# Macaron block: key-routed feed-forward layers around LoRA attention in float32

A Trainium2 kernel in raw Bass, and a series of changes to it. Each change is traced through the code, then its result is given.

The kernel runs a feed-forward block with product-key expert routing, LoRA-adapted projections, softmax attention, an output projection and a further feed-forward stage, with one program per engine and explicit semaphores. Attention goes through 4 iterations of 4 slots, which makes 16 groups of two heads. Each slot owns a `q_stack` and a `k_stack` whose rows 0:64 hold the high and low parts of q and k and whose row 64 adds the negated row maximum. The tensor engine computes the score maxima two groups ahead, the vector engine reduces them, and the scalar engine negates them, sends them by DMA into row 64 and takes the exponentials into `probs`. The value products gather in `mixed_ps`, are copied to `mixed`, turned into `turn_ps` and divided by their sums, and counting semaphores order every handover.

## The inputs

The reference program's inputs, by name, type and shape:

~~~text
L0_attn_x: float32 [2, 1024, 256]
L0_attn_Wq: float32 [256, 256]
L0_attn_bq: float32 [256]
L0_attn_Bq: float32 [16, 256]
L0_attn_Aq: float32 [256, 16]
L0_attn_Wk: float32 [256, 256]
L0_attn_bk: float32 [256]
L0_attn_Bk: float32 [16, 256]
L0_attn_Ak: float32 [256, 16]
L0_attn_Wv: float32 [256, 256]
L0_attn_bv: float32 [256]
L0_attn_Bv: float32 [16, 256]
L0_attn_Av: float32 [256, 16]
L0_attn_Wo: float32 [256, 256]
L0_attn_bo: float32 [256]
L0_attn_Bo: float32 [16, 256]
L0_attn_Ao: float32 [256, 16]
L0_ffn_W_q: float32 [256, 128]
L0_ffn_keys: float32 [2, 64, 64]
L0_ffn_down_embed: float32 [512, 256]
L0_ffn_up_embed: float32 [512, 256]
L0_ffn_gate_w: float32 [256, 1024]
L0_ffn_up_w: float32 [256, 1024]
L0_ffn_down_w: float32 [1024, 256]
~~~

## The kernel

This version passes the check below. Parts that the changes do not touch are left out, as marked.

~~~python
from contextlib import ExitStack
import concourse.bass as bass
from concourse import mybir
F32 = mybir.dt.float32
F32R = mybir.dt.float32r
ALU = mybir.AluOpType
ACT = mybir.ActivationFunctionType
AXIS_X = mybir.AxisListType.X
ds = bass.ds
P = 128
BATCH, SEQ, DIM = 2, 1024, 256
TOKENS = BATCH * SEQ
KT = DIM // P
TILES = TOKENS // P
JT = SEQ // P
CHUNK = 512
CHUNKS = TOKENS // CHUNK
CT = CHUNK // P
HEADS, HD, RANK = 16, 16, 16
LORA_SCALE = 8.0 / RANK
SCORE_SCALE = HD ** -0.5
INTER, EXPERTS, KEYS, RETRIEVAL, TOP = 1024, 512, 64, 128, 8
GRID_ROWS = EXPERTS // KEYS
FT = INTER // P
ET = EXPERTS // P
UNITS = FT + ET
EPS = 1e-5
FIRST = 2
# ... lines 29 to 62 left out
def norm_on_vector(v, n, x_sb, rows_evacuation=None):
# ... lines 64 to 80 left out
    with v.Fori(0, JT // 2) as pair:
# ... lines 82 to 93 left out
        if rows_evacuation is not None:
            for par in range(2):
                v.wait_ge(n.rows_done, j0 + par + 1 + FIRST)
                rows_evacuation(v, j0 + par, par)
def norm_on_gpsimd(pool, n, minus_half):
    pool.wait_ge(n.var_done, 7)
    pool.tensor_tensor(n.rstd[:, :], n.var[:, :], minus_half, ALU.pow).then_inc(n.rstd_done, 1)
def norm_on_tensor(pe, n, ident, rows_weights):
    pe.sem_inc(n.turned, FIRST)
    pe.sem_inc(n.rows_done, FIRST)
# ... lines 104 to 121 left out
def norm_on_scalar(act, n, rows_evacuation=None):
    with act.Fori(0, JT // 2) as pair:
        j0 = pair * 2
        for par in range(2):
            act.wait_ge(n.turned, j0 + par + 1 + FIRST)
            act.wait_ge(n.rows_done, j0 + par + 1)
            act.activation(n.full[:, par, :, :, :], n.turned_ps[:, par, :, :, :], ACT.Copy).then_inc(n.full_done, 1)
            act.activation(n.xhi[:, :, :, ds((j0 + par) * P, P)], n.turned_ps[:, par, :, :, :],
                           ACT.Copy).then_inc(n.hi_done, 1)
        if rows_evacuation is not None:
            for par in range(2):
                act.wait_ge(n.rows_done, j0 + par + 1 + FIRST)
                rows_evacuation(act, j0 + par, par)
def setup_block(nc, outer, sem, dram, keep):
    with ExitStack() as scope:
        def sb(name, shape, dt):
            return scope.enter_context(nc.sbuf_tensor(name, shape, dt))
        wq_rows = sb("wq_rows", [RETRIEVAL // 2, 2, DIM], F32)
        keys_sb = sb("keys_sb", [RETRIEVAL // 2, 2, KEYS], F32)
        fold_ps = scope.enter_context(nc.psum_tensor("fold_ps", [P, KT, 2, 2, KEYS], F32))
# ... lines 142 to 144 left out
        @block.sync
        def _(sp):
            sp.dma_start(wq_rows[:, :, :], dram["retrieval_t"].rearrange("(h d) x -> d h x", h=2)).then_inc(wq_in, 16)
            sp.dma_start(keys_sb[:, :, :], dram["keys"].rearrange("t d k -> d t k")).then_inc(keys_in, 16)
            x_tiles = dram["x"].rearrange("(t p) d -> p t d", p=P)
            for c in range(CHUNKS):
                sp.dma_start(keep["x"][:, c * CT:(c + 1) * CT, :], x_tiles[:, c * CT:(c + 1) * CT, :]
                             ).then_inc(keep["x_in"], 16)
        @block.gpsimd
        def _(pool):
            pool.memset(keep["ident"][:, :], 0.0).then_inc(ident_zero, 1)
            pool.memset(keep["minus_half"][:, :], -0.5).then_inc(keep["ident_done"], 1)
            pool.wait_ge(ident_zero, 1)
            pool.affine_select(out=keep["ident"][:, :], in_=keep["ident"][:, :], compare_op=ALU.not_equal,
                               fill=1.0, base=0, pattern=[[-1, P]], channel_multiplier=1
                               ).then_inc(keep["ident_done"], 1)
        @block.tensor
        def _(pe):
            pe.wait_ge(wq_in, 16)
            pe.wait_ge(keys_in, 16)
            for half in range(2):
                for k in range(KT):
                    for t in range(2):
                        fold = pe.matmul(fold_ps[:, k, t, half, :], wq_rows[:, half, k * P:(k + 1) * P],
                                         keys_sb[:, t, :], start=True, stop=True)
            fold.then_inc(folded, 1)
        @block.vector
        def _(v):
            v.wait_ge(folded, 1)
            v.tensor_copy(keep["route_w"][:, :, :, :, :], fold_ps[:, :, :, :, :]).then_inc(fold_out, 1)
def ffn_block(nc, sem_of, dram, keep, layer):
# ... lines 176 to 178 left out
    with ExitStack() as scope:
        def sb(n, shape, dt):
            return scope.enter_context(nc.sbuf_tensor(f"{name}_{n}", shape, dt))
        def psum(n, shape, dt):
            return scope.enter_context(nc.psum_tensor(f"{name}_{n}", shape, dt))
# ... lines 184 to 224 left out
        with ExitStack() as norm_scope:
            def norm_sb(n, shape, dt):
                return norm_scope.enter_context(nc.sbuf_tensor(n, shape, dt))
            def norm_psum(n, shape, dt):
                return norm_scope.enter_context(nc.psum_tensor(n, shape, dt))
            stage = {w: norm_scope.enter_context(nc.sbuf_tensor(f"{name}_{w}_stage", [P, KT, n], F32))
# ... lines 231 to 233 left out
            @block.sync
            def _(sp):
                for w, _ in parts:
                    sp.dma_start(stage[w][:, :, :], dram[w].rearrange("(k p) f -> p k f", p=P)
                                 ).then_inc(part_in[w], 16)
                sp.dma_start(down[:, :, :], dram["down"].rearrange("(f p) d -> p f d", p=P)).then_inc(down_in, 16)
                sp.dma_start(up_embed[:, :, :], dram["up_embed"].rearrange("(f p) d -> p f d", p=P)
                             ).then_inc(up_embed_in, 16)
            @block.gpsimd
            def _(pool):
                norm_on_gpsimd(pool, n, keep["minus_half"][:, :])
            @block.tensor
            def _(pe):
                pe.wait_ge(keep["ident_done"], 2)
                norm_on_tensor(pe, n, ident[:, :],
                               lambda k, b: keep["route_w"][:, k, b, :, :].rearrange("p h k -> p (h k)"))
            @block.scalar
            def _(act):
                act.sem_inc(n.rows_out, FIRST)
                def routes_out(act, j, par):
                    act.activation(routes[:, j, :, :, :],
                                   n.rows_ps[:, par, 0:4 * KEYS].rearrange("p (b h k) -> p b h k", b=2, h=2),
                                   ACT.Copy).then_inc(n.rows_out, 1)
                norm_on_scalar(act, n, routes_out)
                for w, _ in parts:
                    act.wait_ge(part_in[w], 16)
                    act.activation(hi[w][:, :, :], stage[w][:, :, :], ACT.Copy).then_inc(part_hi, 1)
            @block.vector
            def _(v):
                v.sem_inc(n.lo_done, FIRST)
                if first:
                    v.wait_ge(keep["x_in"], 16 * CHUNKS)
                norm_on_vector(v, n, x_sb)
                for i, (w, _) in enumerate(parts):
                    v.wait_ge(part_hi, i + 1)
                    v.tensor_tensor(lo[w][:, :, :], stage[w][:, :, :], hi[w][:, :, :].bitcast(F32),
                                    ALU.subtract).then_inc(part_lo, 1)
# ... lines 271 to 275 left out
        SCORE_STEPS, SCALE_STEPS, MIX_STEPS = 11, 3, 4
# ... lines 277 to 280 left out
        def _(pe):
            pe.wait_ge(part_lo, len(parts))
            with pe.Fori(0, CHUNKS) as c:
                tokens = n.token_halves(c)
                for u in range(FT):
                    if u >= 2:
                        pe.wait_ge(hidden_done, c * UNITS + u - 1)
                    product3(pe, gate_ps[:, u % 2, :], weight("gate", u), tokens).then_inc(gate_ready, 1)
                    product3(pe, up_ps[:, u % 2, :], weight("up", u), tokens).then_inc(up_ready, 1)
                def expert_product(e):
                    pe.wait_ge(gated_done, c * UNITS + FT + e - 1)
                    product3(pe, gate_ps[:, e % 2, :], weight("down_embed", e), tokens).then_inc(gate_ready, 1)
                def turn_mix(e):
                    if e >= 2:
                        pe.wait_ge(hidden_done, c * UNITS + FT + e - 1)
                    for jh in range(4):
                        turn = pe.transpose(mix_ps[:, e % 2, jh * P:(jh + 1) * P],
                                            mix[:, jh // 2, jh % 2, e * P:(e + 1) * P], ident[:, :])
                    turn.then_inc(mix_turned, 1)
                expert_product(0)
                expert_product(1)
                pe.wait_ge(mixed, (c + 1) * 2 * MIX_STEPS)
                turn_mix(0)
                turn_mix(1)
                for e in range(2, ET):
                    expert_product(e)
                    turn_mix(e)
                pe.wait_ge(down_in, 16)
                pe.wait_ge(up_embed_in, 16)
                for tt in range(CT):
                    if tt >= 2:
                        pe.wait_ge(x_updated, c * CT + tt - 1)
                    for u in range(UNITS):
                        if tt == 0:
                            pe.wait_ge(hidden_done, c * UNITS + u + 1)
                        rhs = down[:, u, :] if u < FT else up_embed[:, u - FT, :]
                        out = pe.matmul(out_ps[:, tt % 2, 0:DIM], hidden[:, u, tt * P:(tt + 1) * P], rhs,
                                        start=(u == 0), stop=(u == UNITS - 1))
                    out.then_inc(out_ready, 1)
        @block.scalar
        def _(act):
            def fetch_routes(j, jp):
                act.activation(r[:, jp, :, :, :], routes[:, j, :, :, :], ACT.Copy).then_inc(route_in, 1)
            def route_exps(j, jp):
                act.wait_ge(scored, (j + 1) * SCORE_STEPS)
                act.activation(expo[:, jp, :, :, :], below[:, jp, :, :, :], ACT.Exp).then_inc(route_exp, 1)
                act.activation(top_exp[:, jp, :, :], top_below[:, jp, :, :], ACT.Exp).then_inc(route_exp, 1)
            def units(c):
                for u in range(UNITS):
                    act.wait_ge(gate_ready, c * UNITS + u + 1)
                    if u >= 2:
                        act.wait_ge(gated_done, c * UNITS + u - 1)
                    act.activation(tanh[:, u % 2, :], gate_ps[:, u % 2, :], ACT.Tanh, scale=0.5
                                   ).then_inc(tanh_done, 1)
            def route(c):
                for jp in range(2):
                    fetch_routes(c * 2 + jp, jp)
                for jp in range(2):
                    route_exps(c * 2 + jp, jp)
            route(0)
            with act.Fori(0, CHUNKS - 1) as c:
                units(c)
                route(c + 1)
            units(CHUNKS - 1)
        @block.gpsimd
        def _(pool):
            with pool.Fori(0, JT // 2) as pair:
                j0 = pair * 2
                for jp in range(2):
                    pool.wait_ge(scaled, (j0 + jp + 1) * SCALE_STEPS)
                    for h in range(2):
                        row = row_exp[:, jp, h, :].unsqueeze(2).broadcast_to([P, GRID_ROWS, KEYS])
                        col = expo[:, jp, 1, h, :].unsqueeze(1).broadcast_to([P, GRID_ROWS, KEYS])
                        pool.tensor_tensor(grid[:, jp, h, :, :], row, col, ALU.mult).then_inc(grid_done, 1)
        @block.vector
        def _(v):
            def score(j, jp):
                def pair_sums(h):
                    v.tensor_tensor(sums[:, jp, h, :, :],
                                    r[:, jp, 0, h, 0:GRID_ROWS].unsqueeze(2).broadcast_to([P, GRID_ROWS, KEYS]),
                                    r[:, jp, 1, h, :].unsqueeze(1).broadcast_to([P, GRID_ROWS, KEYS]),
                                    ALU.add).then_inc(scored, 1)
                v.wait_ge(route_in, j + 1)
                pair_sums(0)
                for b in range(2):
                    for h in range(2):
                        v.max(best[:, jp, b, h, :], r[:, jp, b, h, :]).then_inc(scored, 1)
                v.wait_ge(scored, j * SCORE_STEPS + 5)
                v.tensor_tensor(pairs[:, jp, :, :, :],
                                best[:, jp, 0, :, :].unsqueeze(3).broadcast_to([P, 2, TOP, TOP]),
                                best[:, jp, 1, :, :].unsqueeze(2).broadcast_to([P, 2, TOP, TOP]),
                                ALU.add).then_inc(scored, 1)
                v.tensor_tensor(below[:, jp, :, :, :].rearrange("p b h k -> p (b h) k"),
                                r[:, jp, :, :, :].rearrange("p b h k -> p (b h) k"),
                                best[:, jp, :, :, 0:1].rearrange("p b h o -> p (b h) o").broadcast_to([P, 4, KEYS]),
                                ALU.subtract).then_inc(scored, 1)
                v.wait_ge(scored, j * SCORE_STEPS + 6)
                pair_sums(1)
                for h in range(2):
                    v.max(top[:, jp, h, :], pairs[:, jp, h, :, :]).then_inc(scored, 1)
                v.wait_ge(scored, j * SCORE_STEPS + 10)
                v.tensor_tensor(top_below[:, jp, :, :], top[:, jp, :, :],
                                top[:, jp, :, 0:1].broadcast_to([P, 2, TOP]), ALU.subtract).then_inc(scored, 1)
            def scale(j, jp):
                v.wait_ge(route_exp, (j + 1) * 2)
                v.reduce_sum(total[:, jp, :], top_exp[:, jp, :, :], axis=AXIS_X).then_inc(scaled, 1)
# ... lines 387 to 392 left out
            def blend(j, jp):
                v.wait_ge(grid_done, (j + 1) * 2)
                v.wait_ge(scored, (j + 1) * SCORE_STEPS)
                for h in range(2):
                    v.scalar_tensor_tensor(out=mix[:, jp, h, :],
# ... lines 398 to 400 left out
                                           op0=ALU.is_ge, op1=ALU.mult,
                                           accum_out=inside[:, jp, h:h + 1]).then_inc(mixed, 1)
                v.wait_ge(mixed, j * MIX_STEPS + 2)
                v.tensor_scalar(clipped[:, jp, :], inside[:, jp, :], -1.0, 1.0, ALU.mult, ALU.add).then_inc(mixed, 1)
                v.wait_ge(mixed, j * MIX_STEPS + 3)
                v.tensor_tensor(mix[:, jp, :, EXPERTS - 1], mix[:, jp, :, EXPERTS - 1], clipped[:, jp, :],
                                ALU.add).then_inc(mixed, 1)
            def gate_unit(c, u):
                v.wait_ge(tanh_done, c * UNITS + u + 1)
# ... lines 410 to 445 left out
        @block.sync
        def _(sp):
            if store:
                out_tiles = dram["out"].rearrange("(t p) d -> p t d", p=P)
                with sp.Fori(0, CHUNKS) as c:
                    sp.wait_ge(x_updated, (c + 1) * CT)
                    sp.dma_start(out_tiles[:, ds(c * CT, CT), :], x_sb[:, ds(c * CT, CT), :]).then_inc(stored, 16)
                sp.wait_ge(stored, CHUNKS * 16)
def project_block(nc, sem, dram, keep, attn):
    x_sb, ident = keep["x"], keep["ident"]
    with ExitStack() as scope:
        def sb(n, shape, dt):
            return scope.enter_context(nc.sbuf_tensor(f"proj_{n}", shape, dt))
        def psum(n, shape, dt):
            return scope.enter_context(nc.psum_tensor(f"proj_{n}", shape, dt))
# ... lines 461 to 483 left out
        @block.sync
        def _(sp):
            for p in "qkv":
                sp.dma_start(stage[p][:, :, :], dram[f"w{p}_t"].rearrange("(k p) o -> p k o", p=P)
                             ).then_inc(weights_in[p], 16)
                sp.dma_start(lora_b[p][:, :], dram[f"lora_b{p}"]).then_inc(weights_in[p], 16)
                sp.dma_start(lora_a[p][:, :], dram[f"lora_a{p}_t"]).then_inc(weights_in[p], 16)
            for p in wide:
                sp.dma_start(bias[p][:, :], dram[f"b{p}_columns"]).then_inc(bias_in, 16)
            sp.dma_start(bias_v[:, :], dram["bv"].partition_broadcast(P)).then_inc(bias_in, 16)
        @block.gpsimd
        def _(pool):
            norm_on_gpsimd(pool, n, keep["minus_half"][:, :])
        @block.tensor
        def _(pe):
            for i, p in enumerate("qkv"):
                pe.wait_ge(weights_in[p], 48)
                if i >= 2:
                    pe.wait_ge(whole_done, i - 1)
                for k in range(KT):
                    update = pe.matmul(update_ps[:, i % 2, k, :], lora_b[p][:, k * P:(k + 1) * P], lora_a[p][:, :],
                                       start=True, stop=True)
                update.then_inc(update_ready, 1)
            pe.wait_ge(whole_done, 3)
            norm_on_tensor(pe, n, ident[:, :], lambda k, b: w_v[:, k, :])
            pe.wait_ge(w_lo_done, len(wide))
            with pe.Fori(0, CHUNKS) as c:
                tokens = n.token_halves(c)
                for i, p in enumerate(wide):
                    for f in range(KT):
                        at = slice(f * P, (f + 1) * P)
                        pe.wait_ge(qk_lo_done, c * 4 + i * KT + f + 1)
                        product3(pe, qk_ps[:, f, :],
                                 [(w_hi[p][:, k, at], w_lo[p][:, k, at]) for k in range(KT)],
                                 tokens).then_inc(qk_ready, 1)
        @block.scalar
        def _(act):
            norm_on_scalar(act, n)
            act.wait_ge(whole_done, len(wide))
            for i, p in enumerate(wide):
                act.activation(w_hi[p][:, :, :], whole[p][:, :, :], ACT.Copy).then_inc(w_hi_done, 1)
            act.wait_ge(bias_in, 48)
            with act.Fori(0, CHUNKS) as c:
                for i, p in enumerate(wide):
                    for f in range(KT):
                        act.wait_ge(qk_ready, c * 4 + i * KT + f + 1)
                        act.activation(attn[f"{p}_hi"][:, f, ds(c * CHUNK, CHUNK)], qk_ps[:, f, :], ACT.Identity,
                                       bias=bias[p][:, f:f + 1]).then_inc(qk_hi_done, 1)
        @block.vector
        def _(v):
            v.sem_inc(n.lo_done, FIRST)
            v.sem_inc(n.rows_out, FIRST)
            v.sem_inc(qk_lo_done, FIRST)
            for i, p in enumerate("qkv"):
                v.wait_ge(update_ready, i + 1)
                v.scalar_tensor_tensor(out=whole[p][:, :, :], in0=update_ps[:, i % 2, :, :], scalar=LORA_SCALE,
                                       in1=stage[p][:, :, :], op0=ALU.mult, op1=ALU.add).then_inc(whole_done, 1)
            v.wait_ge(bias_in, 48)
            def v_rows_out(v, j, par):
                for b in range(BATCH):
                    out = attn["v"][:, :, b, j, :, :]
                    done = v.tensor_tensor(
                        out, n.rows_ps[:, par, b * DIM:(b + 1) * DIM].rearrange("p (f h d) -> p f h d", f=KT, d=HD),
                        bias_v[:, :].rearrange("p (f h d) -> p f h d", f=KT, d=HD), ALU.add)
                done.then_inc(n.rows_out, 1)
            norm_on_vector(v, n, x_sb, v_rows_out)
            for i, p in enumerate(wide):
                v.wait_ge(w_hi_done, i + 1)
                v.tensor_tensor(w_lo[p][:, :, :], whole[p][:, :, :], w_hi[p][:, :, :].bitcast(F32),
                                ALU.subtract).then_inc(w_lo_done, 1)
            with v.Fori(0, CHUNKS) as c:
                for i, p in enumerate(wide):
                    for f in range(KT):
                        v.wait_ge(qk_hi_done, c * 4 + i * KT + f + 1)
                        at = ds(c * CHUNK, CHUNK)
                        v.scalar_tensor_tensor(out=attn[f"{p}_lo"][:, f, at], in0=qk_ps[:, f, :],
                                               scalar=bias[p][:, f:f + 1], in1=attn[f"{p}_hi"][:, f, at].bitcast(F32),
                                               op0=ALU.add, op1=ALU.subtract).then_inc(qk_lo_done, 1)
def attention_block(nc, sem, attn):
    SLOTS, HALF = 4, SEQ // 2
    ITS = KT * BATCH
    KEY_TILES = SEQ // P
    STRIP = 32
    ROWS = 4 * HD
    MAXES = 2 * KEY_TILES * 2
    STACK_DMAS = 17
    STEPS = KEY_TILES * 2
    with ExitStack() as scope:
        def sb(n, shape, dt):
            return scope.enter_context(nc.sbuf_tensor(n, shape, dt))
        def psum(n, shape, dt):
            return scope.enter_context(nc.psum_tensor(n, shape, dt))
        q_stack = [sb(f"q_stack{s}", [P, 2, SEQ], F32R) for s in range(SLOTS)]
        k_stack = [sb(f"k_stack{s}", [P, 2, SEQ], F32R) for s in range(SLOTS)]
        values = [sb(f"values{s}", [P, KEY_TILES, 2, STRIP], F32) for s in range(SLOTS)]
        probs = sb("probs", [P, 2, 2, SEQ], F32)
        maxima = sb("maxima", [P, 2, MAXES // 2, 2], F32)
        maximum = sb("maximum", [P, 2, MAXES // 2], F32)
        max_rows = sb("max_rows", [MAXES // 2, 2, P], F32R)
        mixed = sb("mixed_t", [P, HALF], F32)
        inverse = sb("inverse_sum", [P, KEY_TILES // 2, 4], F32)
        score_ps = psum("score_ps", [P, 2, SEQ], F32)
        max_ps = psum("max_ps", [P, 2, HALF], F32)
        mixed_ps = psum("mixed_ps", [P, HALF], F32)
        turn_ps = psum("turn_ps", [P, KEY_TILES // 2, 4, STRIP], F32)
        stacks_in = [sem(f"stacks_in{s}") for s in range(SLOTS)]
        max_in = [sem(f"max_in{s}") for s in range(SLOTS)]
        ones_set = sem("ones_set")
        values_in = sem("values_in")
        tile_scored = sem("tile_scored")
        tile_max = sem("tile_max")
# ... lines 595 to 597 left out
        scores_ready = sem("scores_ready")
        probs_ready = sem("probs_ready")
        probs_used = sem("probs_used")
        mixed_out = sem("mixed_out")
        mixed_turned = [sem(f"mixed_turned{s}") for s in range(SLOTS)]
        inverted = sem("inverted")
        group_out = sem("group_out")
        block = scope.enter_context(nc.Block())
        @block.sync
        def _(sp):
            sp.wait_ge(ones_set, 5 * SLOTS)
            with sp.Fori(0, ITS) as it:
                for s in range(SLOTS):
                    sp.wait_ge(mixed_turned[s], it + 1)
                    for stack, parts in ((q_stack[s], ("q_hi", "q_hi", "q_lo", "q_lo")),
                                         (k_stack[s], ("k_hi", "k_lo", "k_hi", "k_lo"))):
                        for i, part in enumerate(parts):
                            source = attn[part][:, :, :].rearrange("p f n -> p (f n)")
                            for j in range(2):
                                at = s * 2 * HD + j * HD
                                sp.dma_start(stack[i * HD:(i + 1) * HD, j, :].bitcast(F32),
                                             source[at:at + HD, ds(it * SEQ, SEQ)].bitcast(F32)).then_inc(stacks_in[s], 16)
                    sp.dma_start(q_stack[s][ROWS:ROWS + 1, :, :].bitcast(F32),
                                 q_stack[s][ROWS + 1:ROWS + 2, :, :].bitcast(F32)).then_inc(stacks_in[s], 16)
        @block.gpsimd
        def _(pool):
            for s in range(SLOTS):
                pool.memset(values[s][:, :, :, :], 0.0).then_inc(ones_set, 1)
                pool.wait_ge(ones_set, 5 * s + 1)
                pool.memset(values[s][:, :, :, HD:HD + 1], 1.0).then_inc(ones_set, 1)
                pool.wait_ge(ones_set, 5 * s + 2)
                pool.memset(q_stack[s][ROWS:P, :, :].bitcast(F32), 0.0).then_inc(ones_set, 1)
                pool.wait_ge(ones_set, 5 * s + 3)
                pool.memset(k_stack[s][ROWS:P, :, :].bitcast(F32), 0.0).then_inc(ones_set, 1)
                pool.wait_ge(ones_set, 5 * s + 4)
                pool.memset(k_stack[s][ROWS:ROWS + 1, :, :].bitcast(F32), 1.0).then_inc(ones_set, 1)
                pool.wait_ge(ones_set, 5 * s + 5)
            by_group = attn["v"][:, :, :, :, :, :].rearrange("p f b j h d -> p (f b) j (h d)")
            with pool.Fori(0, ITS) as it:
                for s in range(SLOTS):
                    pool.wait_ge(mixed_turned[s], it + 1)
                    pool.tensor_copy(values[s][:, :, :, 0:HD],
                                     by_group[:, it, :, s * 2 * HD:(s + 1) * 2 * HD]
                                     .rearrange("p j (h d) -> p j h d", d=HD)).then_inc(values_in, 1)
        @block.tensor
        def _(pe):
            ident = attn["ident"]
            def max_scores(group, s, indices):
                for i in indices:
                    j, qt, half = i // 16, i // 2 % KEY_TILES, i % 2
                    if isinstance(group, int) and group * MAXES + i < 2:
                        pass
                    else:
                        pe.wait_ge(tile_max, group * MAXES + i - 1)
                    pe.matmul(max_ps[:, i % 2, :], q_stack[s][:, j, qt * P:(qt + 1) * P],
                              k_stack[s][:, j, half * HALF:(half + 1) * HALF], start=True, stop=True
                              ).then_inc(tile_scored, 1)
            def turn_group_max(count, par, groups_out):
                pe.wait_ge(group_max, count)
                pe.wait_ge(group_out, groups_out + 1)
                pe.transpose(turn_ps[0:MAXES // 2, :, :, :].rearrange("p a b c -> p (a b c)")[:, 0:P],
                             maximum[:, par, :], ident).then_inc(max_turned, 1)
            def slot(it, s, last):
                group = it * SLOTS + s
                ahead_slot, ahead_it = (s + 2) % SLOTS, it + (s + 2) // SLOTS
                has_ahead = not (last and s + 2 >= SLOTS)
                has_next = not (last and s + 1 >= SLOTS)
                def ahead(step):
                    if has_ahead:
                        max_scores(group + 2, ahead_slot, range(4 * step, 4 * step + 4))
                def score(kt):
                    for j in range(2):
                        n = kt * 2 + j
                        if n >= 2:
                            pe.wait_ge(probs_ready, group * STEPS + n - 1)
                        for half in range(2):
                            at = slice(half * HALF, (half + 1) * HALF)
                            mm = pe.matmul(score_ps[:, j, at], k_stack[s][:, j, kt * P:(kt + 1) * P],
                                           q_stack[s][:, j, at], start=True, stop=True)
                        mm.then_inc(scores_ready, 1)
                def mix(kt):
                    pe.wait_ge(probs_ready, group * STEPS + kt * 2 + 2)
                    if kt == 0:
                        pe.wait_ge(mixed_out, group + 1)
                        pe.wait_ge(values_in, group + 1)
                    for j in range(2):
                        for half in range(2):
                            strip = (j * 2 + half) * STRIP
                            mm = pe.matmul(mixed_ps[strip:strip + STRIP, :], values[s][:, kt, j, :],
                                           probs[:, kt % 2, j, half * HALF:(half + 1) * HALF],
                                           start=(kt == 0), stop=(kt == KEY_TILES - 1),
                                           tile_position=(0, strip))
                    mm.then_inc(probs_used, 1)
                pe.wait_ge(max_in[s], (it + 1) * 16)
                if has_ahead:
                    pe.wait_ge(stacks_in[ahead_slot], (ahead_it + 1) * STACK_DMAS * 16)
                score(0)
                ahead(0)
                for kt in range(1, KEY_TILES):
                    score(kt)
                    if kt == 1 and has_next:
                        turn_group_max(group + 2, (s + 1) % 2, group * 2)
                    if kt < KEY_TILES - 1:
                        ahead(kt)
                    mix(kt - 1)
                mix(KEY_TILES - 1)
                ahead(KEY_TILES - 1)
                pe.wait_ge(mixed_out, group + 2)
                if has_next:
                    pe.wait_ge(max_negated, group + 2)
                else:
                    pe.wait_ge(group_out, group * 2 + 1)
                for qt in range(KEY_TILES // 2):
                    turn = pe.transpose(turn_ps[:, qt, :, :].rearrange("p a b -> p (a b)"),
                                        mixed[:, qt * P:(qt + 1) * P], ident)
                turn.then_inc(mixed_turned[s], 1)
            for s in range(SLOTS):
                pe.sem_inc(mixed_turned[s], 1)
            pe.wait_ge(ones_set, 5 * SLOTS)
            pe.wait_ge(stacks_in[0], STACK_DMAS * 16)
            max_scores(0, 0, range(MAXES))
            pe.wait_ge(stacks_in[1], STACK_DMAS * 16)
            max_scores(1, 1, range(4))
            turn_group_max(1, 0, 0)
            max_scores(1, 1, range(4, MAXES))
            with pe.Fori(0, ITS - 1) as it:
                for s in range(SLOTS):
                    slot(it, s, False)
            for s in range(SLOTS):
                slot(ITS - 1, s, True)
        @block.scalar
        def _(act):
            def negate_maxima(count, par, s, max_it):
                act.wait_ge(max_turned, count)
                act.activation(max_rows[:, par, :],
                               turn_ps[0:MAXES // 2, :, :, :].rearrange("p a b c -> p (a b c)")[:, 0:P],
                               ACT.Copy, scale=-1.0).then_inc(max_negated, 1)
                act.wait_ge(max_negated, count)
                act.dma_start(q_stack[s][ROWS:ROWS + 1, :, :].rearrange("o j (t q) -> o (j t) q", q=P).bitcast(F32),
                              max_rows[:, par, :].bitcast(F32)).then_inc(max_in[s], 16)
            def slot(it, s, last):
                group = it * SLOTS + s
                has_next = not (last and s + 1 >= SLOTS)
                for n in range(STEPS):
                    act.wait_ge(scores_ready, group * STEPS + n + 1)
                    if n >= 4:
                        act.wait_ge(probs_used, group * KEY_TILES + n // 2 - 1)
                    act.activation(probs[:, n // 2 % 2, n % 2, :], score_ps[:, n % 2, :], ACT.Exp, scale=SCORE_SCALE
                                   ).then_inc(probs_ready, 1)
                    if n == 3 and has_next:
                        negate_maxima(group + 2, (s + 1) % 2, (s + 1) % SLOTS, it)
                act.wait_ge(probs_used, (group + 1) * KEY_TILES)
                act.activation(mixed[:, :], mixed_ps[:, :], ACT.Copy).then_inc(mixed_out, 1)
            act.sem_inc(mixed_out, 1)
            negate_maxima(1, 0, 0, 0)
            with act.Fori(0, ITS - 1) as it:
                for s in range(SLOTS):
                    slot(it, s, False)
            for s in range(SLOTS):
                slot(ITS - 1, s, True)
        @block.vector
        def _(v):
            def take_maxima(group, par, indices):
                for i in indices:
                    v.wait_ge(tile_scored, group * MAXES + i + 1)
                    v.reduce_max(maxima[:, par, i // 2, i % 2:i % 2 + 1], max_ps[:, i % 2, :], axis=AXIS_X
                                 ).then_inc(tile_max, 1)
            def close_maxima(group, par):
                v.wait_ge(tile_max, (group + 1) * MAXES)
                v.tensor_tensor(maximum[:, par, :], maxima[:, par, :, 0], maxima[:, par, :, 1], ALU.max
                                ).then_inc(group_max, 1)
            def write_out(it, s):
                group = it * SLOTS + s
                v.wait_ge(mixed_turned[s], it + 2)
                v.reciprocal(inverse[:, :, :], turn_ps[:, :, :, HD]).then_inc(inverted, 1)
                v.wait_ge(inverted, group + 1)
                for j in range(2):
                    at = s * 2 * HD + j * HD
                    v.tensor_tensor(
                        attn["out"][:, it, :, at:at + HD].rearrange("p (half t) d -> p half t d", half=2),
                        turn_ps[:, :, 2 * j:2 * j + 2, 0:HD].rearrange("p t half d -> p half t d"),
                        inverse[:, :, 2 * j:2 * j + 2].rearrange("p t half -> p half t").unsqueeze(3)
                        .broadcast_to([P, 2, KEY_TILES // 2, HD]),
                        ALU.mult).then_inc(group_out, 1)
            def slot(it, s, last):
                group = it * SLOTS + s
                if not (last and s + 2 >= SLOTS):
                    take_maxima(group + 2, s % 2, range(MAXES))
                    close_maxima(group + 2, s % 2)
                write_out(it, s)
            v.sem_inc(group_out, 1)
            for group in range(2):
                take_maxima(group, group, range(MAXES))
                close_maxima(group, group)
            with v.Fori(0, ITS - 1) as it:
                for s in range(SLOTS):
                    slot(it, s, False)
            for s in range(SLOTS):
                slot(ITS - 1, s, True)
def output_block(nc, sem, dram, keep, attn):
    x_sb, ident = keep["x"], keep["ident"]
    with ExitStack() as scope:
        def sb(n, shape, dt):
            return scope.enter_context(nc.sbuf_tensor(f"o_{n}", shape, dt))
        def psum(n, shape, dt):
            return scope.enter_context(nc.psum_tensor(f"o_{n}", shape, dt))
# ... lines 804 to 822 left out
        @block.sync
        def _(sp):
            sp.dma_start(stage[:, :, :], dram["wo_t"].rearrange("(k p) o -> p k o", p=P)).then_inc(weights_in, 16)
            sp.dma_start(lora_b[:, :], dram["lora_bo"]).then_inc(weights_in, 16)
            sp.dma_start(lora_a[:, :], dram["lora_ao_t"]).then_inc(weights_in, 16)
            sp.dma_start(bias_o[:, :], dram["bo"].partition_broadcast(P)).then_inc(bias_in, 16)
        @block.tensor
        def _(pe):
            pe.sem_inc(turned, FIRST)
            pe.sem_inc(out_ready, FIRST)
            pe.wait_ge(weights_in, 48)
            for k in range(KT):
                update = pe.matmul(update_ps[:, k, :], lora_b[:, k * P:(k + 1) * P], lora_a[:, :],
                                   start=True, stop=True)
            update.then_inc(update_ready, 1)
            pe.wait_ge(whole_done, 1)
            with pe.Fori(0, TILES // 2) as pair:
                for par in range(2):
                    t = pair * 2 + par
                    pe.wait_ge(rows_done, t + 1)
                    pe.wait_ge(columns_done, t + 1)
                    for k in range(KT):
                        turn = pe.transpose(columns_ps[:, par, k * P:(k + 1) * P], rows[:, par, k * P:(k + 1) * P],
                                            ident[:, :])
                    turn.then_inc(turned, 1)
                for par in range(2):
                    t = pair * 2 + par
                    pe.wait_ge(columns_done, t + 1 + FIRST)
                    pe.wait_ge(x_updated, t + 1)
                    for k in range(KT):
                        out = pe.matmul(out_ps[:, par, 0:DIM], columns[:, par, k, :], w_o[:, k, :],
                                        start=(k == 0), stop=(k == KT - 1))
                    out.then_inc(out_ready, 1)
        @block.scalar
        def _(act):
            act.sem_inc(columns_done, FIRST)
            by_tile = attn["out"][:, :, :, :].rearrange("p (f b) j d -> p f (b j) d", f=KT)
            with act.Fori(0, TILES // 2) as pair:
                for par in range(2):
                    t = pair * 2 + par
                    act.wait_ge(turned, t + 1)
                    act.activation(rows[:, par, :].rearrange("p (f d) -> p f d", f=KT), by_tile[:, :, t, :],
                                   ACT.Copy).then_inc(rows_done, 1)
                for par in range(2):
                    t = pair * 2 + par
                    act.wait_ge(turned, t + 1 + FIRST)
                    act.wait_ge(out_ready, t + 1)
                    act.activation(columns[:, par, :, :].rearrange("p k q -> p (k q)"), columns_ps[:, par, 0:DIM],
                                   ACT.Copy).then_inc(columns_done, 1)
        @block.vector
        def _(v):
            v.sem_inc(x_updated, FIRST)
            v.wait_ge(update_ready, 1)
            v.scalar_tensor_tensor(out=w_o[:, :, :], in0=update_ps[:, :, :], scalar=LORA_SCALE,
                                   in1=stage[:, :, :], op0=ALU.mult, op1=ALU.add).then_inc(whole_done, 1)
            v.wait_ge(bias_in, 16)
            with v.Fori(0, TILES // 2) as pair:
                for par in range(2):
                    t = pair * 2 + par
                    v.wait_ge(x_updated, t + 1)
                    v.tensor_tensor(biased[:, par, :], x_sb[:, t, :], bias_o[:, :], ALU.add).then_inc(biased_done, 1)
                for par in range(2):
                    t = pair * 2 + par
                    v.wait_ge(biased_done, t + 1)
                    v.wait_ge(out_ready, t + 1 + FIRST)
                    v.tensor_tensor(x_sb[:, t, :], out_ps[:, par, 0:DIM], biased[:, par, :], ALU.add
                                    ).then_inc(x_updated, 1)
def attention(nc, sem, dram, keep):
    with ExitStack() as scope:
        def sb(name, shape, dt):
            return scope.enter_context(nc.sbuf_tensor(name, shape, dt))
        attn = {"ident": keep["ident"][:, :], "out": sb("attn_out", [P, KT * BATCH, JT, P], F32)}
        with ExitStack() as inner:
            for part in ("q_hi", "q_lo", "k_hi", "k_lo"):
                attn[part] = inner.enter_context(nc.sbuf_tensor(part, [P, KT, TOKENS], F32R))
            attn["v"] = inner.enter_context(nc.sbuf_tensor("v_rows", [P, KT, BATCH, JT, HEADS // KT, HD], F32))
# ... lines 899 to 901 left out
def macaron(nc, dram):
    with ExitStack() as outer:
        def sb(name, shape, dt):
            return outer.enter_context(nc.sbuf_tensor(name, shape, dt))
        def sem(name):
            return outer.enter_context(nc.semaphore(name))
# ... lines 908 to 919 left out
def kernel(L0_attn_x, L0_attn_Wq, L0_attn_bq, L0_attn_Bq, L0_attn_Aq, L0_attn_Wk, L0_attn_bk, L0_attn_Bk,
# ... lines 921 to 941 left out
    for name, a in laid.items():
        arrays[f"in_{name}"] = a = np.ascontiguousarray(a)
        dram[name] = nc.dram_tensor(f"in_{name}", a.shape, mybir.dt.from_np(a.dtype), kind="ExternalInput").ap()
    dram["out"] = nc.dram_tensor("out", (TOKENS, DIM), F32, kind="ExternalOutput").ap()
# ... lines 946 to 949 left out
~~~

## The check

Each version is built for the chip and then run in the instruction-level simulator with its race detector on. The run must end, and the outputs must be finite and agree with the reference within bounds. A version can fail by a data race (a PSUM bank conflict among them), a semaphore race, a deadlock, NaN or inf, wrong values, a read of memory that it has not written, or a refusal by the build. The simulator fills memory that was never written with NaN and refuses most reads of bytes that still belong to an earlier tile.

## Change 1, to the kernel above

~~~diff
--- before.py
+++ after.py
@@ -649,8 +649,8 @@
                         pass
                     else:
                         pe.wait_ge(tile_max, group * MAXES + i - 1)
-                    pe.matmul(max_ps[:, i % 2, :], q_stack[s][:, j, qt * P:(qt + 1) * P],
-                              k_stack[s][:, j, half * HALF:(half + 1) * HALF], start=True, stop=True
+                    pe.matmul(max_ps[:, i % 2, :], q_stack[s][0:ROWS, j, qt * P:(qt + 1) * P],
+                              k_stack[s][0:ROWS, j, half * HALF:(half + 1) * HALF], start=True, stop=True
                               ).then_inc(tile_scored, 1)
             def turn_group_max(count, par, groups_out):
                 pe.wait_ge(group_max, count)
@@ -676,11 +676,12 @@
                                            q_stack[s][:, j, at], start=True, stop=True)
                         mm.then_inc(scores_ready, 1)
                 def mix(kt):
-                    pe.wait_ge(probs_ready, group * STEPS + kt * 2 + 2)
-                    if kt == 0:
-                        pe.wait_ge(mixed_out, group + 1)
-                        pe.wait_ge(values_in, group + 1)
                     for j in range(2):
+                        n = kt * 2 + j
+                        pe.wait_ge(probs_ready, group * STEPS + n + 1)
+                        if n == 0:
+                            pe.wait_ge(mixed_out, group + 1)
+                            pe.wait_ge(values_in, group + 1)
                         for half in range(2):
                             strip = (j * 2 + half) * STRIP
                             mm = pe.matmul(mixed_ps[strip:strip + STRIP, :], values[s][:, kt, j, :],
~~~

`max_scores` now contracts only rows `0:ROWS` of the stacks, and `mix` waits on `probs_ready` once per `j` instead of once per `kt`. Two things are to be checked: whether the maxima need nothing from the rows of `q_stack` and `k_stack` left out, and whether a `probs_ready` count of `group * STEPS + n + 1` covers the half of `probs` that each `j` reads.

Rows 0:64 of the stacks hold the four 16-row parts of q and k. Rows 65:128 are set to 0.0 in both stacks by memset. Row 64 of `k_stack` is 1.0, and row 64 of `q_stack` is cleared by the seventeenth DMA, for which the tensor engine waits through `STACK_DMAS * 16` = 272 before `max_scores`. The rows left out contributed 0 × 1 once and 0 × 0 for 63 rows, so the maxima are the same sums.

`probs_ready` rises once per Exp, 16 times per group, on a strict FIFO queue. Step n writes `probs[:, n // 2 % 2, n % 2, :]`. `mix` at (kt, j) has n = 2 * kt + j and reads `probs[:, kt % 2, j, ...]`, the same half. A count of `group * STEPS + n + 1` includes that Exp.

At j = 1 the count equals the earlier 2 * kt + 2, so no wait asks for more. The `mixed_out` and `values_in` waits stay in front of the first matmul. `probs_used` still rises on the j = 1, half = 1 matmul, and matmuls complete in program order, so it covers both halves.

Verdict: it passes the check.

Result: the version passed the check.

## Change 2, on top of change 1

~~~diff
--- before.py
+++ after.py
@@ -566,21 +566,21 @@
     STRIP = 32
     ROWS = 4 * HD
     MAXES = 2 * KEY_TILES * 2
-    STACK_DMAS = 17
     STEPS = KEY_TILES * 2
+    PROBS = 3
     with ExitStack() as scope:
         def sb(n, shape, dt):
             return scope.enter_context(nc.sbuf_tensor(n, shape, dt))
         def psum(n, shape, dt):
             return scope.enter_context(nc.psum_tensor(n, shape, dt))
-        q_stack = [sb(f"q_stack{s}", [P, 2, SEQ], F32R) for s in range(SLOTS)]
-        k_stack = [sb(f"k_stack{s}", [P, 2, SEQ], F32R) for s in range(SLOTS)]
+        q_stack = [sb(f"q_stack{s}", [ROWS + 1, 2, SEQ], F32R) for s in range(SLOTS)]
+        k_stack = [sb(f"k_stack{s}", [ROWS + 1, 2, SEQ], F32R) for s in range(SLOTS)]
         values = [sb(f"values{s}", [P, KEY_TILES, 2, STRIP], F32) for s in range(SLOTS)]
-        probs = sb("probs", [P, 2, 2, SEQ], F32)
+        probs = sb("probs", [P, PROBS, SEQ], F32)
         maxima = sb("maxima", [P, 2, MAXES // 2, 2], F32)
         maximum = sb("maximum", [P, 2, MAXES // 2], F32)
         max_rows = sb("max_rows", [MAXES // 2, 2, P], F32R)
-        mixed = sb("mixed_t", [P, HALF], F32)
+        mixed = sb("mixed_t", [P, 2, HALF], F32)
         inverse = sb("inverse_sum", [P, KEY_TILES // 2, 4], F32)
         score_ps = psum("score_ps", [P, 2, SEQ], F32)
         max_ps = psum("max_ps", [P, 2, HALF], F32)
@@ -605,7 +605,6 @@
         block = scope.enter_context(nc.Block())
         @block.sync
         def _(sp):
-            sp.wait_ge(ones_set, 5 * SLOTS)
             with sp.Fori(0, ITS) as it:
                 for s in range(SLOTS):
                     sp.wait_ge(mixed_turned[s], it + 1)
@@ -617,21 +616,15 @@
                                 at = s * 2 * HD + j * HD
                                 sp.dma_start(stack[i * HD:(i + 1) * HD, j, :].bitcast(F32),
                                              source[at:at + HD, ds(it * SEQ, SEQ)].bitcast(F32)).then_inc(stacks_in[s], 16)
-                    sp.dma_start(q_stack[s][ROWS:ROWS + 1, :, :].bitcast(F32),
-                                 q_stack[s][ROWS + 1:ROWS + 2, :, :].bitcast(F32)).then_inc(stacks_in[s], 16)
         @block.gpsimd
         def _(pool):
             for s in range(SLOTS):
                 pool.memset(values[s][:, :, :, :], 0.0).then_inc(ones_set, 1)
-                pool.wait_ge(ones_set, 5 * s + 1)
+                pool.wait_ge(ones_set, 3 * s + 1)
                 pool.memset(values[s][:, :, :, HD:HD + 1], 1.0).then_inc(ones_set, 1)
-                pool.wait_ge(ones_set, 5 * s + 2)
-                pool.memset(q_stack[s][ROWS:P, :, :].bitcast(F32), 0.0).then_inc(ones_set, 1)
-                pool.wait_ge(ones_set, 5 * s + 3)
-                pool.memset(k_stack[s][ROWS:P, :, :].bitcast(F32), 0.0).then_inc(ones_set, 1)
-                pool.wait_ge(ones_set, 5 * s + 4)
+                pool.wait_ge(ones_set, 3 * s + 2)
                 pool.memset(k_stack[s][ROWS:ROWS + 1, :, :].bitcast(F32), 1.0).then_inc(ones_set, 1)
-                pool.wait_ge(ones_set, 5 * s + 5)
+                pool.wait_ge(ones_set, 3 * s + 3)
             by_group = attn["v"][:, :, :, :, :, :].rearrange("p f b j h d -> p (f b) j (h d)")
             with pool.Fori(0, ITS) as it:
                 for s in range(SLOTS):
@@ -685,13 +678,13 @@
                         for half in range(2):
                             strip = (j * 2 + half) * STRIP
                             mm = pe.matmul(mixed_ps[strip:strip + STRIP, :], values[s][:, kt, j, :],
-                                           probs[:, kt % 2, j, half * HALF:(half + 1) * HALF],
+                                           probs[:, n % PROBS, half * HALF:(half + 1) * HALF],
                                            start=(kt == 0), stop=(kt == KEY_TILES - 1),
                                            tile_position=(0, strip))
-                    mm.then_inc(probs_used, 1)
+                        mm.then_inc(probs_used, 1)
                 pe.wait_ge(max_in[s], (it + 1) * 16)
                 if has_ahead:
-                    pe.wait_ge(stacks_in[ahead_slot], (ahead_it + 1) * STACK_DMAS * 16)
+                    pe.wait_ge(stacks_in[ahead_slot], (ahead_it + 1) * 256)
                 score(0)
                 ahead(0)
                 for kt in range(1, KEY_TILES):
@@ -710,14 +703,14 @@
                     pe.wait_ge(group_out, group * 2 + 1)
                 for qt in range(KEY_TILES // 2):
                     turn = pe.transpose(turn_ps[:, qt, :, :].rearrange("p a b -> p (a b)"),
-                                        mixed[:, qt * P:(qt + 1) * P], ident)
+                                        mixed[:, s % 2, qt * P:(qt + 1) * P], ident)
                 turn.then_inc(mixed_turned[s], 1)
             for s in range(SLOTS):
                 pe.sem_inc(mixed_turned[s], 1)
-            pe.wait_ge(ones_set, 5 * SLOTS)
-            pe.wait_ge(stacks_in[0], STACK_DMAS * 16)
+            pe.wait_ge(ones_set, 3 * SLOTS)
+            pe.wait_ge(stacks_in[0], 256)
             max_scores(0, 0, range(MAXES))
-            pe.wait_ge(stacks_in[1], STACK_DMAS * 16)
+            pe.wait_ge(stacks_in[1], 256)
             max_scores(1, 1, range(4))
             turn_group_max(1, 0, 0)
             max_scores(1, 1, range(4, MAXES))
@@ -741,14 +734,14 @@
                 has_next = not (last and s + 1 >= SLOTS)
                 for n in range(STEPS):
                     act.wait_ge(scores_ready, group * STEPS + n + 1)
-                    if n >= 4:
-                        act.wait_ge(probs_used, group * KEY_TILES + n // 2 - 1)
-                    act.activation(probs[:, n // 2 % 2, n % 2, :], score_ps[:, n % 2, :], ACT.Exp, scale=SCORE_SCALE
+                    if n >= PROBS:
+                        act.wait_ge(probs_used, group * STEPS + n - PROBS + 1)
+                    act.activation(probs[:, n % PROBS, :], score_ps[:, n % 2, :], ACT.Exp, scale=SCORE_SCALE
                                    ).then_inc(probs_ready, 1)
                     if n == 3 and has_next:
                         negate_maxima(group + 2, (s + 1) % 2, (s + 1) % SLOTS, it)
-                act.wait_ge(probs_used, (group + 1) * KEY_TILES)
-                act.activation(mixed[:, :], mixed_ps[:, :], ACT.Copy).then_inc(mixed_out, 1)
+                act.wait_ge(probs_used, (group + 1) * STEPS)
+                act.activation(mixed[:, s % 2, :], mixed_ps[:, :], ACT.Copy).then_inc(mixed_out, 1)
             act.sem_inc(mixed_out, 1)
             negate_maxima(1, 0, 0, 0)
             with act.Fori(0, ITS - 1) as it:
~~~

The stacks shrink to `ROWS + 1` partitions without the reset of row `ROWS`, `probs` becomes a ring of `PROBS` slots counted per step, and `mixed` gets two halves. Two things are to be checked: whether each `probs` slot is rewritten only after the `mix` matmuls that read it, and whether row `ROWS` of both stacks is written, in order, before each `score` that reads it.

The Exp of step n writes slot n % 3. From n = 3 on it waits for `probs_used` of 16 * group + n - 2. That semaphore now rises once per step, on the half = 1 matmul, and matmuls complete in program order. Steps 0 to n - 3 are therefore read, and n - 3 was the slot's last user. Steps 0 to 2 follow the previous group's wait for `(group + 1) * STEPS`, all 16 readers. Of `mix(kt - 1)`, Exp 2 * kt + 1 needs the j = 0 half alone. That half needs Exp 2 * kt - 2 and stands behind `score(kt)`, which needs Exp 2 * kt - 1, so no circle forms.

The 16 part DMAs fill rows 0:64 and make exactly 256 per pass. Row 64 of `k_stack` is set once, and the tensor engine first waits for `ones_set` of 3 * 4 = 12. Row 64 of `q_stack` is written whole by the DMA in `negate_maxima`, and `pe.wait_ge(max_in[s], (it + 1) * 16)` precedes `score(0)`. That slot's next row DMA is issued behind `scores_ready` of a later group, after the old reads. `max_scores` stops at row 63, so nothing needs a zero there.

Verdict: it passes the check.

Result: the version passed the check.

## Change 3, to the kernel above

~~~diff
--- before.py
+++ after.py
@@ -605,7 +605,6 @@
         block = scope.enter_context(nc.Block())
         @block.sync
         def _(sp):
-            sp.wait_ge(ones_set, 5 * SLOTS)
             with sp.Fori(0, ITS) as it:
                 for s in range(SLOTS):
                     sp.wait_ge(mixed_turned[s], it + 1)
~~~

The sync engine no longer waits for `ones_set` to reach `5 * SLOTS` before it starts the stack DMAs. Two things are to be checked: whether the DMA from row `ROWS + 1` to row `ROWS` of `q_stack` is ordered after the memset of `q_stack[s][ROWS:P]`, and whether the other sixteen DMAs of a slot touch only bytes that no gpsimd memset writes.

The tensor engine's part begins with `pe.sem_inc(mixed_turned[s], 1)` for every slot, in front of its own wait on `ones_set`. At it = 0 the line `sp.wait_ge(mixed_turned[s], it + 1)` asks for 1, so it passes without any gpsimd work. The memset of `q_stack[0][ROWS:P]` is the third of slot 0 on gpsimd, behind waits for `ones_set` of 1 and 2.

The row DMA of slot 0 reads row 65 and writes row 64, both inside that memset's range. In this block the sync engine's only wait in front of it is the one on `mixed_turned[0]`. Nothing orders this read, or this write, after the memset. Row 65 can still hold what was there before the memset, and with 1.0 in row 64 of `k_stack` such a value in row 64 would reach the maxima.

The other sixteen DMAs write `stack[i * HD:(i + 1) * HD, j, :]` with i up to 3, rows 0:64. The memsets write `values[s]` and rows 64:128, so these bytes are disjoint and need no wait. The DMA out of row `ROWS + 1` of `q_stack[0]` is the data race.

Verdict: it fails with a data race.

Result: the version failed with a data race.

~~~text
RaceCondition: Single-core race (core 0)
READ(q_stack0) without proper synchronization with prior op WRITE(q_stack0) which is Pool instruction #30, but this READ is only synchronized with Pool instructions through #27. The current op is SDMA packets on HWDGE queue of SP (qSPDynamicHW) engines 0,1,2,3,4,5,6,7,8,9,10,11,12,13,14,15 (#39 on engine 0).
Prior Instruction I-1863 :  PL Memset wait:S[ones_set]>=2 out=[dt.float32@q_stack0_set+131072:[[2048, 64], [1, 2048]]] mode=Const constant=0  update:S[ones_set]++1
Current Instruction I-1728 :  SP DMACopy out=[dt.float32@q_stack0_set+131072:[[2048, 1], [128, 16], [1, 128]]] in=[dt.float32@q_stack0_set+133120:[[2048, 1], [128, 16], [1, 128]]] queue=qSPDynamicHW mode=Copy oob_is_err=True cce_op=AluOpType.bypass single_packet=False ant_dge_precooked=False  update:S[stacks_in0]+=16
~~~

## Change 4, on top of change 2

~~~diff
--- before.py
+++ after.py
@@ -696,7 +696,7 @@
                     mix(kt - 1)
                 mix(KEY_TILES - 1)
                 ahead(KEY_TILES - 1)
-                pe.wait_ge(mixed_out, group + 2)
+                pe.wait_ge(mixed_out, group + 1)
                 if has_next:
                     pe.wait_ge(max_negated, group + 2)
                 else:
~~~

The wait on `mixed_out` before the closing transposes of `slot` asks for `group + 1` instead of `group + 2`; the scalar engine's initial `sem_inc` of `mixed_out` stays. Two things are to be checked: whether this group's copy into `mixed[:, s % 2, :]` is complete before the transposes read it, and whether the waits on `max_negated` or `group_out` that follow order that copy.

`act.sem_inc(mixed_out, 1)` sets the count to 1 before any copy, and each group's copy adds 1. The copy of a group brings it to group + 2. A wait for `group + 1` is met by the copies of earlier groups, and in group 0 by the `sem_inc` alone. `mix(KEY_TILES - 1)` has waited for Exp step 15, but the copy is the next scalar instruction and stands behind `act.wait_ge(probs_used, (group + 1) * STEPS)`, which only that last `mix` fulfils. `ahead(KEY_TILES - 1)` waits on `tile_max`, a vector count.

`max_negated` reaches 1 before the loop and group + 2 at n == 3 of this group. That is 12 Exps in front of the copy on a strict FIFO queue, so it does not cover the copy. In group 15 the branch waits for `group_out` of 31, which is 1 plus the 30 products of groups 0 to 14.

In group 0 the transposes can therefore read `mixed[:, 0, ...]` while the scalar engine has not yet written it. This is a data race on `mixed`, in a half that no copy has filled yet.

Verdict: it fails with a data race.

Result: the version failed with a data race.

~~~text
RaceCondition: Single-core race (core 0)
READ(mixed_t) without proper synchronization with prior op WRITE(mixed_t) which is Activation instruction #154, but this READ is only synchronized with Activation instructions through #153.
Prior Instruction I-3834 : ACT Activation wait:S[probs_used]>=R[Activation_tmp_3831] out=[dt.float32@mixed_t_set:[[1024, 128], [1, 512]]] in=[dt.float32@mixed_ps_set:[[512, 128], [1, 512]], 0, 1, 0] func=ActivationFunctionType.Copy  update:S[mixed_out]++1
Current Instruction I-2344 :  PE Matmult wait:S[max_negated]>=R[PE_tmp_2077] out=[dt.float32@turn_ps_set:[[512, 128], [1, 128]]] in=[dt.float32@ident_set:[[128, 128], [1, 128]], dt.float32@mixed_t_set:[[1024, 128], [1, 128]]] start_tensor_calc=True stop_tensor_calc=True is_transpose=True tile_size=(128, 128) tile_position=(0, 0) 
~~~

## Change 5, on top of change 2

~~~diff
--- before.py
+++ after.py
@@ -519,7 +519,6 @@
         @block.scalar
         def _(act):
             norm_on_scalar(act, n)
-            act.wait_ge(whole_done, len(wide))
             for i, p in enumerate(wide):
                 act.activation(w_hi[p][:, :, :], whole[p][:, :, :], ACT.Copy).then_inc(w_hi_done, 1)
             act.wait_ge(bias_in, 48)
@@ -607,7 +606,7 @@
         def _(sp):
             with sp.Fori(0, ITS) as it:
                 for s in range(SLOTS):
-                    sp.wait_ge(mixed_turned[s], it + 1)
+                    sp.wait_ge(mixed_turned[s], it)
                     for stack, parts in ((q_stack[s], ("q_hi", "q_hi", "q_lo", "q_lo")),
                                          (k_stack[s], ("k_hi", "k_lo", "k_hi", "k_lo"))):
                         for i, part in enumerate(parts):
@@ -628,7 +627,7 @@
             by_group = attn["v"][:, :, :, :, :, :].rearrange("p f b j h d -> p (f b) j (h d)")
             with pool.Fori(0, ITS) as it:
                 for s in range(SLOTS):
-                    pool.wait_ge(mixed_turned[s], it + 1)
+                    pool.wait_ge(mixed_turned[s], it)
                     pool.tensor_copy(values[s][:, :, :, 0:HD],
                                      by_group[:, it, :, s * 2 * HD:(s + 1) * 2 * HD]
                                      .rearrange("p j (h d) -> p j h d", d=HD)).then_inc(values_in, 1)
@@ -647,7 +646,7 @@
                               ).then_inc(tile_scored, 1)
             def turn_group_max(count, par, groups_out):
                 pe.wait_ge(group_max, count)
-                pe.wait_ge(group_out, groups_out + 1)
+                pe.wait_ge(group_out, groups_out)
                 pe.transpose(turn_ps[0:MAXES // 2, :, :, :].rearrange("p a b c -> p (a b c)")[:, 0:P],
                              maximum[:, par, :], ident).then_inc(max_turned, 1)
             def slot(it, s, last):
@@ -673,7 +672,7 @@
                         n = kt * 2 + j
                         pe.wait_ge(probs_ready, group * STEPS + n + 1)
                         if n == 0:
-                            pe.wait_ge(mixed_out, group + 1)
+                            pe.wait_ge(mixed_out, group)
                             pe.wait_ge(values_in, group + 1)
                         for half in range(2):
                             strip = (j * 2 + half) * STRIP
@@ -696,17 +695,15 @@
                     mix(kt - 1)
                 mix(KEY_TILES - 1)
                 ahead(KEY_TILES - 1)
-                pe.wait_ge(mixed_out, group + 2)
+                pe.wait_ge(mixed_out, group + 1)
                 if has_next:
                     pe.wait_ge(max_negated, group + 2)
                 else:
-                    pe.wait_ge(group_out, group * 2 + 1)
+                    pe.wait_ge(group_out, group * 2)
                 for qt in range(KEY_TILES // 2):
                     turn = pe.transpose(turn_ps[:, qt, :, :].rearrange("p a b -> p (a b)"),
                                         mixed[:, s % 2, qt * P:(qt + 1) * P], ident)
                 turn.then_inc(mixed_turned[s], 1)
-            for s in range(SLOTS):
-                pe.sem_inc(mixed_turned[s], 1)
             pe.wait_ge(ones_set, 3 * SLOTS)
             pe.wait_ge(stacks_in[0], 256)
             max_scores(0, 0, range(MAXES))
@@ -742,7 +739,6 @@
                         negate_maxima(group + 2, (s + 1) % 2, (s + 1) % SLOTS, it)
                 act.wait_ge(probs_used, (group + 1) * STEPS)
                 act.activation(mixed[:, s % 2, :], mixed_ps[:, :], ACT.Copy).then_inc(mixed_out, 1)
-            act.sem_inc(mixed_out, 1)
             negate_maxima(1, 0, 0, 0)
             with act.Fori(0, ITS - 1) as it:
                 for s in range(SLOTS):
@@ -762,7 +758,7 @@
                                 ).then_inc(group_max, 1)
             def write_out(it, s):
                 group = it * SLOTS + s
-                v.wait_ge(mixed_turned[s], it + 2)
+                v.wait_ge(mixed_turned[s], it + 1)
                 v.reciprocal(inverse[:, :, :], turn_ps[:, :, :, HD]).then_inc(inverted, 1)
                 v.wait_ge(inverted, group + 1)
                 for j in range(2):
@@ -779,7 +775,6 @@
                     take_maxima(group + 2, s % 2, range(MAXES))
                     close_maxima(group + 2, s % 2)
                 write_out(it, s)
-            v.sem_inc(group_out, 1)
             for group in range(2):
                 take_maxima(group, group, range(MAXES))
                 close_maxima(group, group)
~~~

The initial increments of `mixed_turned`, `mixed_out` and `group_out` go, with their waits lowered by one, and the scalar engine's wait on `whole_done` in `project_block` is removed. Two things are to be checked: whether `norm_on_scalar` already orders the reads of `whole` after their writes, and whether every wait on the three semaphores still demands the same real completions, first pass included.

In `project_block` three `scalar_tensor_tensor` writes of `whole` raise `whole_done` to 3, and `pe.wait_ge(whole_done, 3)` stands before the call of `norm_on_tensor`. That function opens with `pe.sem_inc(n.turned, FIRST)` and `pe.sem_inc(n.rows_done, FIRST)`. The scalar engine's first waits in `norm_on_scalar` ask for `turned` of 0 + 1 + FIRST = 3, which includes those two counts, and for `rows_done` of 1. Its reads of `whole` follow on the same engine, so they come after all three writes.

The three counters now start at 0 instead of 1. `mixed_turned[s]` is awaited at it, it and it + 1; `mixed_out` at group and group + 1; `group_out` at 2 * group in both places. Each threshold fell by the 1 that left the counter, so it demands the same completions.

A zero on the first pass guards a first use of stack rows 0:64, `values` (whose memsets gpsimd has awaited), `mixed_ps` and, in the turn before the loop, `turn_ps`. Group 0's turn overwrites `turn_ps` after `max_in[0]` of 16, a DMA issued behind the Copy that read it.

Verdict: it passes the check.

Result: the version passed the check.

## Change 6, on top of change 2

~~~diff
--- before.py
+++ after.py
@@ -647,7 +647,7 @@
                               ).then_inc(tile_scored, 1)
             def turn_group_max(count, par, groups_out):
                 pe.wait_ge(group_max, count)
-                pe.wait_ge(group_out, groups_out + 1)
+                pe.wait_ge(group_out, groups_out)
                 pe.transpose(turn_ps[0:MAXES // 2, :, :, :].rearrange("p a b c -> p (a b c)")[:, 0:P],
                              maximum[:, par, :], ident).then_inc(max_turned, 1)
             def slot(it, s, last):
~~~

The wait on `group_out` in `turn_group_max` asks for `groups_out` instead of `groups_out + 1`; the vector engine's initial `sem_inc` of `group_out` stays. Two things are to be checked: whether both products of the preceding `write_out` have read `turn_ps` before this transpose overwrites it, and whether that order also holds in last-iteration slots where `ahead` issues no `max_scores`.

`v.sem_inc(group_out, 1)` starts the count at 1, and each `write_out` adds 2. A wait for 2 * group then proves only 2 * group - 1 products, so the second product of group - 1 is not covered. It reads `turn_ps` on 128 partitions, and the transpose writes partitions 0:16. `turn_ps` holds 4 * 4 * 32 floats, 2048 bytes, one bank. The Trainium skill's page "PSUM — Partial Sum Buffer" states that two engines on one bank and quadrant collide, reads included.

With `ahead`, `ahead(0)` precedes the turn, and its index 2 waits for `tile_max` of (group + 2) * 32 + 1. The vector engine issues that reduction after `write_out` of group - 1 on a strict FIFO queue, so both products are past.

In the last iteration at s = 2, group 14, `has_ahead` is false and `has_next` true. `turn_group_max(16, 1, 28)` passes at 1 + 26 + 1, the first product of group 13. `group_max` of 16 comes from `close_maxima(15, 1)`, which precedes that `write_out`. The transpose can write the bank of `turn_ps` while the second product reads it.

Verdict: it fails with a data race.

Result: the version failed with a data race.

~~~text
PsumBankConflict: PSUM bank conflict (core 0): PE WRITE(turn_ps) and the earlier DVE READ(turn_ps) both use PSUM bank 7, partitions 0-31, and nothing orders them: the earlier instruction is DVE instruction #961 and engine PE is only synchronized with DVE instructions through #960. Two engines may not access one 2048-byte PSUM bank within the same 32-partition quadrant at the same time, reads included and whether or not their bytes overlap (here partitions 0-127 on DVE and 0-15 on PE): the bank is one single-ported RAM per partition and the hardware does not arbitrate. On trn2 the NEFF runs to completion and NRT reports TRAINIUM_NC_ERROR_TYPE_PSUM_COLLISION (NRT_EXEC_COMPLETED_WITH_ERR, code 1004), a colliding read can return corrupted data and a colliding Activation or DVE write is mostly dropped; measured for every pairing of a PE write, an Activation read or write and a DVE read or write in one block, clean across quadrants and across banks. Order the two with a semaphore wait, or put them on different banks. (neuron-cc's scheduler fences such pairs, in a pass concourse does not run; Tile serializes the accesses to each PSUM bank.)
[cut]
~~~

## Change 7, on top of change 2

~~~diff
--- before.py
+++ after.py
@@ -607,7 +607,7 @@
         def _(sp):
             with sp.Fori(0, ITS) as it:
                 for s in range(SLOTS):
-                    sp.wait_ge(mixed_turned[s], it + 1)
+                    sp.wait_ge(mixed_turned[s], it)
                     for stack, parts in ((q_stack[s], ("q_hi", "q_hi", "q_lo", "q_lo")),
                                          (k_stack[s], ("k_hi", "k_lo", "k_hi", "k_lo"))):
                         for i, part in enumerate(parts):
@@ -628,7 +628,7 @@
             by_group = attn["v"][:, :, :, :, :, :].rearrange("p f b j h d -> p (f b) j (h d)")
             with pool.Fori(0, ITS) as it:
                 for s in range(SLOTS):
-                    pool.wait_ge(mixed_turned[s], it + 1)
+                    pool.wait_ge(mixed_turned[s], it)
                     pool.tensor_copy(values[s][:, :, :, 0:HD],
                                      by_group[:, it, :, s * 2 * HD:(s + 1) * 2 * HD]
                                      .rearrange("p j (h d) -> p j h d", d=HD)).then_inc(values_in, 1)
@@ -647,7 +647,7 @@
                               ).then_inc(tile_scored, 1)
             def turn_group_max(count, par, groups_out):
                 pe.wait_ge(group_max, count)
-                pe.wait_ge(group_out, groups_out + 1)
+                pe.wait_ge(group_out, groups_out)
                 pe.transpose(turn_ps[0:MAXES // 2, :, :, :].rearrange("p a b c -> p (a b c)")[:, 0:P],
                              maximum[:, par, :], ident).then_inc(max_turned, 1)
             def slot(it, s, last):
@@ -673,7 +673,7 @@
                         n = kt * 2 + j
                         pe.wait_ge(probs_ready, group * STEPS + n + 1)
                         if n == 0:
-                            pe.wait_ge(mixed_out, group + 1)
+                            pe.wait_ge(mixed_out, group)
                             pe.wait_ge(values_in, group + 1)
                         for half in range(2):
                             strip = (j * 2 + half) * STRIP
@@ -696,17 +696,15 @@
                     mix(kt - 1)
                 mix(KEY_TILES - 1)
                 ahead(KEY_TILES - 1)
-                pe.wait_ge(mixed_out, group + 2)
+                pe.wait_ge(mixed_out, group + 1)
                 if has_next:
                     pe.wait_ge(max_negated, group + 2)
                 else:
-                    pe.wait_ge(group_out, group * 2 + 1)
+                    pe.wait_ge(group_out, group * 2)
                 for qt in range(KEY_TILES // 2):
                     turn = pe.transpose(turn_ps[:, qt, :, :].rearrange("p a b -> p (a b)"),
                                         mixed[:, s % 2, qt * P:(qt + 1) * P], ident)
                 turn.then_inc(mixed_turned[s], 1)
-            for s in range(SLOTS):
-                pe.sem_inc(mixed_turned[s], 1)
             pe.wait_ge(ones_set, 3 * SLOTS)
             pe.wait_ge(stacks_in[0], 256)
             max_scores(0, 0, range(MAXES))
@@ -742,7 +740,6 @@
                         negate_maxima(group + 2, (s + 1) % 2, (s + 1) % SLOTS, it)
                 act.wait_ge(probs_used, (group + 1) * STEPS)
                 act.activation(mixed[:, s % 2, :], mixed_ps[:, :], ACT.Copy).then_inc(mixed_out, 1)
-            act.sem_inc(mixed_out, 1)
             negate_maxima(1, 0, 0, 0)
             with act.Fori(0, ITS - 1) as it:
                 for s in range(SLOTS):
@@ -762,7 +759,7 @@
                                 ).then_inc(group_max, 1)
             def write_out(it, s):
                 group = it * SLOTS + s
-                v.wait_ge(mixed_turned[s], it + 2)
+                v.wait_ge(mixed_turned[s], it + 1)
                 v.reciprocal(inverse[:, :, :], turn_ps[:, :, :, HD]).then_inc(inverted, 1)
                 v.wait_ge(inverted, group + 1)
                 for j in range(2):
@@ -779,7 +776,6 @@
                     take_maxima(group + 2, s % 2, range(MAXES))
                     close_maxima(group + 2, s % 2)
                 write_out(it, s)
-            v.sem_inc(group_out, 1)
             for group in range(2):
                 take_maxima(group, group, range(MAXES))
                 close_maxima(group, group)
~~~

The initial increments of `mixed_turned`, `mixed_out` and `group_out` are removed, and the waits on these semaphores are lowered by one. Two things are to be checked: whether every wait on the three semaphores, across all engines, still demands the same real completions as before, and whether the waits that ask for zero on the first pass guard nothing that must already have happened.

Three producers remain: the closing transposes add 1 to `mixed_turned[s]`, each copy adds 1 to `mixed_out`, and each `write_out` adds 2 to `group_out`. The counters start at 0 instead of 1. Seven waits use them. `mixed_turned[s]` is awaited at it by sync and gpsimd and at it + 1 by vector. The tensor engine awaits `mixed_out` at group in `mix` and group + 1 before the closing transposes. It awaits `group_out` at `groups_out`, which is 2 * group, and at `group * 2` in group 15. Each fell by exactly 1, so group + 1 still includes this group's copy and 2 * group both products of group - 1.

The zero waits stand at first uses. Sync writes rows 0:64 of the stacks, and the memsets there write row 64. Gpsimd fills `values` after its own wait for `ones_set` of 12. `mixed_ps` has no earlier writer in group 0. The turn before the loop is the first use of `turn_ps`. Group 0's turn follows `max_in[0]` of 16, whose DMA is issued after `act.wait_ge(max_negated, count)`, so the Copy has read the first turn.

Verdict: it passes the check.

Result: the version passed the check.
